# A change to a kernel

A Trainium2 kernel in raw Bass. Each change is traced through the code before it is run; then its result is given, and at the end why.

## The inputs

From the reference program:

~~~python
kernel_name = 'mk_adaln_ffn_d2_seqx_r8_b8cb38'
~~~

The reference program's inputs, by name, type and shape:

~~~text
x: float32 [8, 128, 512]
itok_B_3_7: int32 [8]
itok_B_2_6: int32 [8]
L0_cond_weight: float32 [8, 512, 512]
L0_ffn_gate_q: int32 [1792, 512]
L0_ffn_gate_absmax: float32 [14336]
L0_ffn_up_q: int32 [1792, 512]
L0_ffn_up_absmax: float32 [14336]
L0_ffn_down_q: int32 [512, 1792]
L0_ffn_down_absmax: float32 [14336]
L1_cond_W_gate: float32 [1376, 512]
L1_cond_W_up: float32 [1376, 512]
L1_cond_W_down: float32 [512, 1376]
L1_cond_A_gate: float32 [1, 16, 16, 512]
L1_cond_B_gate: float32 [1, 16, 1376, 16]
L1_cond_A_up: float32 [1, 16, 16, 512]
L1_cond_B_up: float32 [1, 16, 1376, 16]
L1_cond_A_down: float32 [1, 16, 16, 1376]
L1_cond_B_down: float32 [1, 16, 512, 16]
L1_ffn_w_gate: float32 [256, 512]
L1_ffn_s_wgate: float32 [256]
L1_ffn_w_up: float32 [256, 512]
L1_ffn_s_wup: float32 [256]
L1_ffn_w_down: float32 [512, 256]
L1_ffn_s_wdown: float32 [512]
L1_ffn_inv_gate: float32 [512]
L1_ffn_inv_up: float32 [512]
L1_ffn_inv_inter: float32 [256]
~~~

## The kernel

This version passes the check below. Parts that the changes do not touch are left out, as marked.

~~~python
from contextlib import ExitStack
import concourse.bass as bass
from concourse import mybir
ALU = mybir.AluOpType
ACT = mybir.ActivationFunctionType
AX_X = mybir.AxisListType.X
F32 = mybir.dt.float32
F32R = mybir.dt.float32r
BF16 = mybir.dt.bfloat16
I32 = mybir.dt.int32
I8 = mybir.dt.int8
P = 128
B, S, H = 8, 128, 512
T = B * S
HK = H // P
HALF = T // 2
M0 = 1792
MT = M0 // P
F1 = 1376
FT = -(-F1 // P)
FLAST = F1 - (FT - 1) * P
I1 = 256
IK = I1 // P
RANK = 16
R2 = 2 * RANK
LSTACK = 3 * R2
GU = HK * 2 * P
DM = MT // 2
DN = DM * P
NG = MT
ND = 2 * HK
HI, LO = 0, 1
QMAX = 127.0
ROUND = 12582912.0
P_LINES = [(0.08134990185499191, -0.0017696022987365723), (0.09180294722318649, -0.02929653413593769),
           (0.12190717458724976, -0.16882604360580444), (0.2770431637763977, -1.2163453102111816)]
N_LINES = [(0.30380722880363464, 1.1266505718231201), (0.1301555633544922, 0.12570476531982422),
           (0.09966795146465302, 0.014562471769750118), (0.09105003625154495, 0.0)]
LINES = 2 * len(P_LINES) - 1
LUTS = 7
RING = 4
def build(nc, x_t, ids0, ids1, cond_w, nf_gu_q, nf_gu_s, nf_dn_q, nf_dn_s, w1_gu, w1_gu_last, w1_dn,
          lora_a, lora_b, lora_ad, lora_bd, wq_gu, wq_dn, rows, ident, rank_mask, batch_mask, out):
    n_exp0, n_exp1 = cond_w.shape[0], lora_a.shape[0]
    lora_sel = nc.dram_tensor("lora_sel", (R2, FT, B, P), F32, kind="Internal").ap()
    x1_tok = nc.dram_tensor("x1_tok", (B, P, H), F32, kind="Internal").ap()
    with ExitStack() as ctx:
        base = -(-nc.sbuf_base // 64) * 64
        top = [base]
        def region(nbytes):
            at = top[0]
            top[0] += nbytes
            return at
        def at(name, offset, shape, dt):
            return nc.alloc_sbuf_tensor_at(name, shape, dt, offset=offset)
        def sem(name):
            return ctx.enter_context(nc.semaphore(name))
        r_wide = region(28672 * 4)
        r_mid = region(8192 * 4)
        r_ring = region(4096 * 4)
        r_stage = region(4096 * 4)
        r_xs = region(2048 * 4)
        r_lut = region(5120 * 4)
        r_idx = region(2048)
        x_f = at("x_f", r_wide, [P, 4, HK, S], F32)
        cond_f = at("cond_f", r_wide + 2048 * 4, [P, 4, HK, H], F32)
# ... lines 67 to 92 left out
        td_blocks = at("td_blocks", o_tail + 1024 * 4, [P, T], F32)
        wqd_split = at("wqd_split", o_tail + 2048 * 4, [P, 2, IK, H], F32R)
        wqg_split = at("wqg_split", r_ring, [P, 2, HK, 2 * I1], F32R)
        consts = at("consts", r_lut, [P, 9 * I1], F32)
        q_t = at("q_t", r_lut + 2560 * 4, [P, 2, HK, P], F32R)
        qi_t = at("qi_t", r_lut + 4608 * 4, [P, IK, P], F32R)
        x2b = at("x2b", r_xs, [P, H], BF16)
        xsm = at("xsm", r_xs + 256 * 4, [P, 2, H], F32)
        q_b = at("q_b", r_xs + 1280 * 4, [P, 2, H], BF16)
        bd_all = at("bd_all", r_idx, [P, H], F32)
        gu_f = at("gu_f", r_stage + 1024 * 4, [P, 2, I1], F32)
        it_f = at("it_f", r_stage + 1536 * 4, [P, I1], F32)
        it_b = at("it_b", r_stage + 1792 * 4, [P, I1], BF16)
        qi_b = at("qi_b", r_stage + 1920 * 4, [P, I1], BF16)
        x1_res = at("x1_res", r_stage + 2048 * 4, [P, 2, H], F32)
        res = at("res", r_stage + 3072 * 4, [P, 2, H], F32)
        ident_f = at("ident_f", region(P * 4), [P, P], F32)
        ident_b = at("ident_b", region(P * 2), [P, P], BF16)
        mask = at("mask", region(32), [P, 2], F32)
        quant = at("quant", region(64), [P, 2, 3], F32)
        quant_i = at("quant_i", region(32), [P, 2, 3], F32)
        batch_of = at("batch_of", region(32), [P, B], F32)
        keep = at("keep", region(32), [P, 2, 2], F32)
        ids_sb = at("ids_sb", region(64), [1, 2 * B], I32)
        ps = ctx.enter_context(nc.psum_tensor("ps", [P, 8, 512], F32))
        ps_b = [ps[:, i, :].bitcast(BF16) for i in range(8)]
        inv_gu = consts[:, 0:2 * H]
        inv_it = consts[:, 1024:1024 + I1]
        s_gu = consts[:, 1280:1280 + 2 * I1]
        s_dn = consts[:, 1792:1792 + H]
        ids_in = sem("ids_in")
        ident_in = sem("ident_in")
        mask_in = sem("mask_in")
        x_in = [sem(f"x_in{i}") for i in range(2)]
        cond_in = [sem(f"cond_in{i}") for i in range(4)]
        nf_in = [sem(f"nf_in{i}") for i in range(RING)]
# ... lines 129 to 139 left out
        pe_t, t_scaled, t_hi, t_lo = sem("pe_t"), sem("t_scaled"), sem("t_hi"), sem("t_lo")
        pe_x1, x1_out = sem("pe_x1"), sem("x1_out")
        x1_stored = [sem(f"x1_stored{i}") for i in range(4)]
        w1_in = [sem(f"w1_in{i}") for i in range(2)]
        w1hi, w1lo, bhi, blo = sem("w1hi"), sem("w1lo"), sem("bhi"), sem("blo")
        pe_f = sem("pe_f")
        fsilu, fmul, fhi, flo = sem("fsilu"), sem("fmul"), sem("fhi"), sem("flo")
        wd_in = [sem(f"wd_in{i}") for i in range(3)]
        wdhi, wdlo = sem("wdhi"), sem("wdlo")
        wq_in = [sem(f"wq_in{i}") for i in range(2)]
        wqhi, wqlo = sem("wqhi"), sem("wqlo")
        rows_in = sem("rows_in")
        ad_in, bd_in = sem("ad_in"), sem("bd_in")
        adhi, adlo = sem("adhi"), sem("adlo")
        pe_td, td_cp, pe_main, x2b_done = sem("pe_td"), sem("td_cp"), sem("pe_main"), sem("x2b_done")
        qsteps, pe_tq, qt_cp = sem("qsteps"), sem("pe_tq"), sem("qt_cp")
        pe_g, gsteps, g_scaled, g_silu = sem("pe_g"), sem("gsteps"), sem("g_scaled"), sem("g_silu")
        qi_done, pe_ti, qit_cp, pe_out = sem("qi_done"), sem("pe_ti"), sem("qit_cp"), sem("pe_out")
        x1_back = [sem(f"x1_back{i}") for i in range(2)]
        isteps, fsteps, res_done = sem("isteps"), sem("fsteps"), sem("res_done")
        stored = [sem(f"stored{i}") for i in range(2)]
        def wd(f, hl):
            if f < 2:
                return wd_early[:, f, hl, :]
            return wd_late[:, f - 2, hl, :] if f < FT - 1 else wd_last[0:FLAST, hl, :]
        def frows(f):
            return P if f < FT - 1 else FLAST
        def chunk(n, c):
            return slice(c * n // 2, (c + 1) * n // 2)
        QS = 14
        GS = 9
        block = ctx.enter_context(nc.Block())
        @block.sync
        def _(sp):
            def nf_load(q_src, s_src, u, w):
                sp.dma_start(chunk_q[:, u, 0:w], q_src).then_inc(nf_in[u], 16)
                for half in range(2):
                    sp.dma_start(chunk_f[64 * half:64 * half + 64, u, 512:512 + w],
                                 s_src[half:half + 1, :].to_broadcast([64, w])).then_inc(nf_in[u], 16)
            def one(i):
                return bass.ds(i, 1)
            def gu_load(j, c, u):
                w = GU // 2
                cols = slice(c * w, (c + 1) * w)
                if isinstance(j, int):
                    nf_load(nf_gu_q[j, :, cols], nf_gu_s[j, :, cols], u, w)
                else:
                    nf_load(nf_gu_q[one(j), :, cols].rearrange("a p n -> (a p) n"),
                            nf_gu_s[one(j), :, cols].rearrange("a p n -> (a p) n"), u, w)
            sp.dma_start(ids_sb[:, 0:B], ids0).then_inc(ids_in, 16)
            sp.dma_start(ids_sb[:, B:], ids1).then_inc(ids_in, 16)
            for b in range(B):
# ... lines 192 to 199 left out
                if b in (0, 1, 4, 5):
                    g = b if b < 2 else b - 2
                    gu_load(g // 2, g % 2, g)
            sp.dma_start(ident_f[:], ident).then_inc(ident_in, 16)
# ... lines 204 to 238 left out
            def w1_load(j, slot, w_src, width):
                sp.dma_start(stage[:, slot, 0:HK * 2 * width], w_src).then_inc(w1_in[slot], 16)
                for g in range(3):
                    if width == P:
                        src = lora_sel[:, one(j)] if not isinstance(j, int) else lora_sel[:, j:j + 1]
                        sp.dma_start(stage[R2 * g:R2 * g + R2, slot, GU:2 * GU],
                                     src.rearrange("r a b f -> r (a b f)")).then_inc(w1_in[slot], 16)
                    else:
                        sp.dma_start(stage[R2 * g:R2 * g + R2, slot, GU:GU + B * width].rearrange("r (b f) -> r b f", b=B),
                                     lora_sel[:, FT - 1, :, 0:width]).then_inc(w1_in[slot], 16)
# ... lines 249 to 279 left out
            for i in range(4):
                sp.wait_ge(x1_stored[i], 16 * (B // 4))
            sp.dma_start(consts[:, :], rows.to_broadcast([P, 9 * I1])).then_inc(rows_in, 16)
            sp.wait_ge(wdlo, 4)
            sp.dma_start(stage[:, 1, 0:2 * H].rearrange("p (t n) -> p t n", t=2),
# ... lines 285 to 291 left out
            for b in range(2):
                sp.dma_start(x1_res[:, b % 2, :], x1_tok[b]).then_inc(x1_back[b % 2], 16)
            for b in range(B):
                if b >= 2:
                    sp.wait_ge(res_done, b - 1)
                    sp.dma_start(out[b - 2], res[:, b % 2, :]).then_inc(stored[b % 2], 16)
                    sp.dma_start(x1_res[:, b % 2, :], x1_tok[b]).then_inc(x1_back[b % 2], 16)
            for b in range(B - 2, B):
                sp.wait_ge(res_done, b + 1)
                sp.dma_start(out[b], res[:, b % 2, :]).then_inc(stored[b % 2], 16)
            for i in range(2):
                sp.wait_ge(stored[i], 16 * (B // 2))
        @block.gpsimd
        def _(pool):
            def nf_split(j, slot, n, c):
                g = 2 * j + c
# ... lines 308 to 311 left out
                cols = chunk(n, c)
                pool.wait_ge(luts, LUTS * (g + 1))
                pool.tensor_tensor(whole, code, scale, ALU.mult).then_inc(scaled, 1)
                if c == 0 and (not isinstance(j, int) or j >= 2):
                    if isinstance(j, int) and j >= NG + 2:
                        pool.wait_ge(pe_dn, j - NG - 1)
                    else:
                        pool.wait_ge(pe_gu, 2 * (j - 1))
                pool.tensor_tensor(w_split[:, slot, HI, cols], code, scale, ALU.mult).then_inc(scaled, 1)
                pool.wait_ge(scaled, 2 * (g + 1))
                pool.tensor_tensor(w_split[:, slot, LO, cols], whole, w_split[:, slot, HI, cols].bitcast(F32),
                                   ALU.subtract).then_inc(split, 1)
            def h_lo(j, slot, t):
                n = 2 * j + t
                cols = slice(t * HALF, (t + 1) * HALF)
                hj = h_split[:, j, :, :] if isinstance(j, int) else h_split[:, bass.ds(j, 1), :, :].rearrange("p a h n -> p (a h) n")
                pool.wait_ge(hhi, n + 1)
                pool.tensor_tensor(hj[:, LO, cols], xs[:, slot, cols], hj[:, HI, cols].bitcast(F32),
                                   ALU.subtract).then_inc(hsplit, 1)
            def x1_lo(o, t):
                cols = slice(t * HALF, (t + 1) * HALF)
                x1 = xs[:, o % 2, cols] if o < HK - 1 else x1_f[:, o, cols]
                pool.wait_ge(x1hi, 2 * o + t + 1)
                pool.tensor_tensor(x1_split[:, LO, o, cols], x1, x1_split[:, HI, o, cols].bitcast(F32),
                                   ALU.subtract).then_inc(x1lo, 1)
            for j in range(2):
                nf_split(j, j, GU, 0)
                nf_split(j, j, GU, 1)
            with pool.Fori(1, NG // 2) as i:
                for par in range(2):
                    j = 2 * i + par
# ... lines 343 to 354 left out
                    x1_lo(o - 2, 1)
                nf_split(NG + 2 * o, 0, DN, 1)
                nf_split(NG + 2 * o + 1, 1, DN, 0)
                nf_split(NG + 2 * o + 1, 1, DN, 1)
                x1_lo(o - 1, 0)
            x1_lo(HK - 2, 1)
            o = HK - 1
            for t in range(2):
                cols = slice(t * HALF, (t + 1) * HALF)
                pool.wait_ge(x1add, 2 * o + t + 1)
                pool.tensor_scalar(x1_split[:, HI, o, cols], x1_f[:, o, cols], 1.0, 0.0, ALU.mult,
                                   ALU.add).then_inc(x1hi, 1)
                if t == 0:
                    pool.wait_ge(a_wide_done, 1)
                x1_lo(o, t)
        @block.scalar
        def _(act):
            def nf_lines(j, slot, n, c):
                g = 2 * j + c
                first = isinstance(j, int) and g < 1
                w = n // 2
                r = chunk_f[:, 2 * slot + c, 0:w]
                act.wait_ge(r_ready, g + 1)
                def line(dst, coef, free):
                    if free is not None and not first:
                        act.wait_ge(luts, LUTS * (g - 1) + free)
                    act.activation(dst, r, ACT.Copy, scale=coef[0], bias=coef[1]).then_inc(lines, 1)
                if not isinstance(j, int) or g >= 2:
                    act.wait_ge(split, g - 1)
                line(lut_p[:, c, 0:w], P_LINES[0], None)
                line(line_p[:, 0, 0:w], P_LINES[1], 1)
                line(lut_n[:, c, 0:w], N_LINES[0], None)
                line(line_p[:, 1, 0:w], P_LINES[2], 3)
                line(line_n[:, 0, 0:w], N_LINES[1], 4)
                line(line_p[:, 2, 0:w], P_LINES[3], 5)
                line(line_n[:, 1, 0:w], N_LINES[2], 6)
            def h_silu(j, par):
                for t in range(2):
                    n = 2 * j + t
                    act.wait_ge(pe_gu, n + 1)
                    if t == 0 and (not isinstance(j, int) or j >= 2):
                        act.wait_ge(hsplit, 2 * (j - 1))
                    act.activation(xs[:, par, t * HALF:(t + 1) * HALF], ps[:, 4 * par + 2 * t, :],
                                   ACT.Silu).then_inc(silu, 1)
            def copy(dst, src):
                return act.activation(dst, src, ACT.Copy)
            def h_hi(j, par):
                hj = h_split[:, j, :, :] if isinstance(j, int) else \
                    h_split[:, bass.ds(j, 1), :, :].rearrange("p a h n -> p (a h) n")
                for t in range(2):
                    cols = slice(t * HALF, (t + 1) * HALF)
                    act.wait_ge(hmul, 2 * j + t + 1)
                    copy(hj[:, HI, cols], xs[:, par, cols]).then_inc(hhi, 1)
            def y_hi(b):
                act.wait_ge(pe_y, b + 1)
                copy(y_split[:, HI, :, b * S:(b + 1) * S],
                     ps[:, b, :].rearrange("p (o s) -> p o s", o=HK)).then_inc(yhi, 1)
            nf_lines(0, 0, GU, 0)
            nf_lines(0, 0, GU, 1)
# ... lines 414 to 453 left out
            def w1_hi(j, par, width):
                act.wait_ge(w1_in[par], w1_fill(j, par))
                if not isinstance(j, int) or j >= 2:
                    act.wait_ge(pe_f, 2 * (j - 1))
                n = HK * 2 * width
                copy(w_split[:, par, HI, 0:n], stage[:, par, 0:n]).then_inc(w1hi, 1)
                if isinstance(j, int) and j < 2:
                    act.wait_ge(pe_dn, ND)
                copy(b_stack[0:LSTACK, par, :, 0:width],
                     stage[0:LSTACK, par, GU:GU + B * width].rearrange("r (b f) -> r b f", b=B)).then_inc(bhi, 1)
            def w1_fill(j, par):
                return 64 * (j // 2 + 1) if isinstance(j, int) else 32 * (j - par) + 64
            def f_silu(j, par, rows_):
                for t in range(2):
                    act.wait_ge(pe_f, 2 * j + t + 1)
                    if t == 0 and (not isinstance(j, int) or j >= 2):
                        act.wait_ge(flo, 2 * (j - 1))
                        act.wait_ge(fhi, 2 * (j - 1))
                    act.activation(xs[0:rows_, par, t * HALF:(t + 1) * HALF], ps[0:rows_, 4 - 4 * par + 2 * t, :],
                                   ACT.Silu).then_inc(fsilu, 1)
            def f_hi(j, par, rows_):
                aj = act_split[0:rows_, j, :, :] if isinstance(j, int) else \
                    act_split[0:rows_, bass.ds(j, 1), :, :].rearrange("p a h n -> p (a h) n")
                for t in range(2):
                    act.wait_ge(fmul, 2 * j + t + 1)
                    cols = slice(t * HALF, (t + 1) * HALF)
                    copy(aj[:, HI, cols], xs[0:rows_, par, cols]).then_inc(fhi, 1)
# ... lines 481 to 483 left out
            for t in range(2):
                cols = slice(t * HALF, (t + 1) * HALF)
                act.wait_ge(pe_t, t + 1)
                for g in range(2):
                    act.activation(t_sel[0:LSTACK, g, cols], ps[0:LSTACK, t, :], ACT.Copy,
                                   scale=mask[0:LSTACK, g:g + 1]).then_inc(t_scaled, 1)
                act.wait_ge(t_scaled, 2 * (t + 1))
# ... lines 491 to 508 left out
            def wd_hi(f):
                fill = f // 4
                act.wait_ge(wd_in[fill], 32 if fill == 2 else 16)
                r = frows(f)
                copy(wd(f, HI), stage[0:r, (fill + 1) % 2, (f % 4) * H:(f % 4 + 1) * H]).then_inc(wdhi, 1)
# ... lines 514 to 520 left out
                if j == FT - 2:
                    act.wait_ge(pe_f, 2 * FT)
                    for f in range(2, 6):
                        wd_hi(f)
            for f in range(6, FT):
                wd_hi(f)
            act.wait_ge(wq_in[0], 16)
            copy(wqg_split[:, HI].rearrange("p k n -> p (k n)"), stage[:, 0, :]).then_inc(wqhi, 1)
            act.wait_ge(wq_in[1], 16)
            copy(wqd_split[:, HI].rearrange("p k n -> p (k n)"), stage[:, 1, 0:IK * H]).then_inc(wqhi, 1)
            for b in range(1, B + 3):
                if b <= B:
                    act.wait_ge(pe_main, b)
                    if b >= 2:
                        act.wait_ge(qsteps, QS * (b - 1))
                    copy(x2b[:], ps[:, (b - 1) % 2, :]).then_inc(x2b_done, 1)
                if 3 <= b:
                    act.wait_ge(pe_ti, b - 2)
                    if b >= 4:
                        act.wait_ge(pe_out, b - 3)
                    copy(qi_t[:].rearrange("p k s -> p (k s)"), ps_b[5][:, 0:IK * P]).then_inc(qit_cp, 1)
                if b <= B:
                    for g in range(2):
                        act.wait_ge(pe_tq, 2 * b - 1 + g)
                        if b >= 2:
                            act.wait_ge(pe_g, 2 * b - 3 + g)
                        else:
                            act.wait_ge(pe_td, 1)
                        copy(q_t[:, g].rearrange("p k s -> p (k s)"),
                             ps_b[2 + g][:, 0:HK * P]).then_inc(qt_cp, 1)
                if 2 <= b <= B + 1:
                    act.wait_ge(g_scaled, b - 1)
                    act.activation(gu_f[:, 0, :], gu_f[:, 0, :], ACT.Silu).then_inc(g_silu, 1)
        @block.vector
        def _(dve):
            def nf_r(slot, c, w, fill):
                u = 2 * slot + c
                dve.wait_ge(nf_in[u], 48 * fill)
                dve.tensor_scalar(chunk_f[:, u, 0:w], chunk_q[:, u, 0:w], -7.0, None, ALU.add).then_inc(r_ready, 1)
            def nf_lut(j, slot, n, c, n2, fill=None, between=None):
                g = 2 * j + c
                w = n // 2
                p_, n_ = lut_p[:, c, 0:w], lut_n[:, c, 0:w]
                r = chunk_f[:, 2 * slot + c, 0:w]
                dve.wait_ge(lines, LINES * g + 2)
                dve.scalar_tensor_tensor(out=p_, in0=p_, scalar=0.0, in1=line_p[:, 0, 0:w], op0=ALU.max,
                                         op1=ALU.max).then_inc(luts, 1)
                dve.wait_ge(lines, LINES * g + 3)
                dve.scalar_tensor_tensor(out=n_, in0=r, scalar=N_LINES[3][0], in1=n_, op0=ALU.mult,
                                         op1=ALU.min).then_inc(luts, 1)
                if between is not None:
                    h_mul(between, slot, 1)
                for k in range(1, 3):
                    dve.wait_ge(lines, LINES * g + 2 + 2 * k)
                    dve.wait_ge(luts, LUTS * g + 2 * k - 1)
                    dve.tensor_tensor(p_, p_, line_p[:, k, 0:w], ALU.max).then_inc(luts, 1)
                    dve.wait_ge(lines, LINES * g + 3 + 2 * k)
                    dve.wait_ge(luts, LUTS * g + 2 * k)
                    dve.tensor_tensor(n_, n_, line_n[:, k - 1, 0:w], ALU.min).then_inc(luts, 1)
                if n2:
                    nf_r(1 - slot, c, n2 // 2, (j + 1) // 2 + 1 if fill is None else fill)
                dve.wait_ge(luts, LUTS * g + 6)
                dve.scalar_tensor_tensor(out=p_, in0=n_, scalar=0.0, in1=p_, op0=ALU.min, op1=ALU.add).then_inc(luts, 1)
            def h_mul(j, par, t):
                cols = slice(t * HALF, (t + 1) * HALF)
                dve.wait_ge(silu, 2 * j + t + 1)
                dve.tensor_tensor(xs[:, par, cols], xs[:, par, cols], ps[:, 4 * par + 2 * t + 1, :],
                                  ALU.mult).then_inc(hmul, 1)
            def sub(dst, whole, hi):
                return dve.tensor_tensor(dst, whole, hi.bitcast(F32), ALU.subtract)
            nf_r(0, 0, GU // 2, 1)
            nf_r(0, 1, GU // 2, 1)
            def y_lo(b):
                dve.wait_ge(yhi, b + 1)
                tok = slice(b * S, (b + 1) * S)
                sub(y_split[:, LO, :, tok], ps[:, b, :].rearrange("p (o s) -> p o s", o=HK),
                    y_split[:, HI, :, tok]).then_inc(ylo, 1)
# ... lines 598 to 622 left out
            def x1_add(o, par):
                for t in range(2):
                    cols = slice(t * HALF, (t + 1) * HALF)
                    dve.wait_ge(pe_dn, 2 * (o + 1))
                    dve.wait_ge(x_in[par], 16 * (o // 2 + 1))
                    x1 = xs[:, par, cols] if o < HK - 1 else x1_f[:, o, cols]
                    dve.tensor_tensor(x1, xs[:, par, cols], ps[:, 2 * o + t, :], ALU.add).then_inc(x1add, 1)
            for o in range(1, HK):
                more = DN if o < HK - 1 else 0
# ... lines 632 to 637 left out
            for o in range(HK - 1):
                dve.wait_ge(x1lo, 2 * (o + 1))
                dve.tensor_tensor(x1_f[:, o, :], x1_split[:, HI, o, :].bitcast(F32), x1_split[:, LO, o, :].bitcast(F32),
                                  ALU.add).then_inc(x1_back_f, 1)
            x1_add(HK - 1, (HK - 1) % 2)
            def w1_lo(j, par, width):
                n = HK * 2 * width
                dve.wait_ge(w1hi, j + 1)
                sub(w_split[:, par, LO, 0:n], stage[:, par, 0:n], w_split[:, par, HI, 0:n]).then_inc(w1lo, 1)
                mid = slice(R2, 2 * R2)
                dve.wait_ge(bhi, j + 1)
                sub(b_stack[mid, par, :, 0:width],
                    stage[mid, par, GU:GU + B * width].rearrange("r (b f) -> r b f", b=B),
                    b_stack[mid, par, :, 0:width]).then_inc(blo, 1)
            def f_mul(j, par, rows_):
                for t in range(2):
                    cols = slice(t * HALF, (t + 1) * HALF)
                    dve.wait_ge(fsilu, 2 * j + t + 1)
                    dve.tensor_tensor(xs[0:rows_, par, cols], xs[0:rows_, par, cols],
                                      ps[0:rows_, 5 - 4 * par + 2 * t, :], ALU.mult).then_inc(fmul, 1)
            def f_lo(j, par, rows_):
                aj = act_split[0:rows_, j, :, :] if isinstance(j, int) else \
                    act_split[0:rows_, bass.ds(j, 1), :, :].rearrange("p a h n -> p (a h) n")
                for t in range(2):
                    cols = slice(t * HALF, (t + 1) * HALF)
                    dve.wait_ge(fhi, 2 * j + t + 1)
                    sub(aj[:, LO, cols], xs[0:rows_, par, cols], aj[:, HI, cols]).then_inc(flo, 1)
            for b in range(B):
                dve.wait_ge(pe_x1, b + 1)
                if b >= 4:
                    dve.wait_ge(x1_stored[b % 4], 16 * (b // 4))
                dve.tensor_copy(x1_cp[:, b % 4, :], ps[:, b, :]).then_inc(x1_out, 1)
            w1_lo(0, 0, P)
            w1_lo(1, 1, P)
# ... lines 672 to 690 left out
            def wd_lo(f):
                fill = f // 4
                dve.wait_ge(wdhi, f + 1)
                r = frows(f)
                sub(wd(f, LO), stage[0:r, (fill + 1) % 2, (f % 4) * H:(f % 4 + 1) * H], wd(f, HI)).then_inc(wdlo, 1)
# ... lines 696 to 704 left out
            for f in range(6, FT):
                wd_lo(f)
            dve.wait_ge(mask_in, 32)
            dve.wait_ge(pe_td, 1)
            for t in range(2):
                own = batch_of[:, 4 * t:4 * t + 4].rearrange("p (b a) -> p b a", a=1).to_broadcast([P, 4, S])
                dve.tensor_tensor(td_blocks[:, t * HALF:(t + 1) * HALF].rearrange("p (b s) -> p b s", b=4),
                                  ps[:, 2 + t, :].rearrange("p (b s) -> p b s", b=4), own, ALU.mult).then_inc(td_cp, 1)
            dve.wait_ge(wqhi, 1)
            sub(wqg_split[:, LO].rearrange("p k n -> p (k n)"), stage[:, 0, :],
                wqg_split[:, HI].rearrange("p k n -> p (k n)")).then_inc(wqlo, 1)
            dve.wait_ge(wqhi, 2)
            sub(wqd_split[:, LO].rearrange("p k n -> p (k n)"), stage[:, 1, 0:IK * H],
                wqd_split[:, HI].rearrange("p k n -> p (k n)")).then_inc(wqlo, 1)
            def q_step(b, k, g, done):
                if k > 0:
                    dve.wait_ge(qsteps, done)
                row = xsm[:, g, :]
                scale, inverse = keep[:, b % 2, g:g + 1], quant[:, g, 1:2]
                if k == 0:
                    step = dve.tensor_tensor(row, x2b[:], inv_gu[:, g * H:(g + 1) * H], ALU.mult)
                elif k == 1:
                    step = dve.tensor_reduce(quant[:, g, 0:1], row, AX_X, ALU.max, apply_absolute_value=True)
                elif k == 2:
                    if b >= 2:
                        dve.wait_ge(gsteps, GS * (b - 2) + 2)
                    step = dve.tensor_scalar(scale, quant[:, g, 0:1], 1.0 / QMAX, 1e-8, ALU.mult, ALU.max)
                elif k == 3:
                    step = dve.reciprocal(inverse, scale)
                elif k == 4:
                    step = dve.tensor_scalar(row, row, inverse, QMAX, ALU.mult, ALU.min)
                elif k == 5:
                    step = dve.tensor_scalar(row, row, -QMAX, ROUND, ALU.max, ALU.add)
                else:
                    if b >= 1:
                        dve.wait_ge(pe_tq, 2 * b - 1 + g)
                    step = dve.tensor_scalar(q_b[:, g, :], row, -ROUND, None, ALU.add)
                step.then_inc(qsteps, 1)
            def quantise(b):
                n0 = QS * b
                dve.wait_ge(x2b_done, b + 1)
                if b < B - 1:
                    for k in range(QS // 2):
                        for g in range(2):
                            q_step(b, k, g, n0 + 2 * k - 1 + g)
                else:
                    for g in range(2):
                        for k in range(QS // 2):
                            q_step(b, k, g, n0 + QS // 2 * g + k)
            def inter(b):
                n0 = GS * b
                dve.wait_ge(qsteps, QS * (b + 1))
                for g in range(2):
                    dve.wait_ge(pe_g, 2 * b + g + 1)
                    step = dve.scalar_tensor_tensor(out=gu_f[:, g, :], in0=ps[:, 4 + 3 * g, 0:I1],
                                                   scalar=keep[:, b % 2, g:g + 1], in1=s_gu[:, g * I1:(g + 1) * I1],
                                                   op0=ALU.mult, op1=ALU.mult)
                    step.then_inc(gsteps, 1)
                    if g == 0:
                        dve.wait_ge(gsteps, n0 + 1)
                        dve.engine_nop().then_inc(g_scaled, 1)
                dve.wait_ge(gsteps, n0 + 2)
                dve.wait_ge(g_silu, b + 1)
                dve.tensor_tensor(gu_f[:, 0, :], gu_f[:, 0, :], gu_f[:, 1, :], ALU.mult).then_inc(gsteps, 1)
                dve.wait_ge(gsteps, n0 + 3)
                dve.tensor_scalar(it_b[:], gu_f[:, 0, :], 10.0, -10.0, ALU.min, ALU.max).then_inc(gsteps, 1)
                dve.wait_ge(gsteps, n0 + 4)
                dve.tensor_tensor(it_f[:], it_b[:], inv_it, ALU.mult).then_inc(gsteps, 1)
                dve.wait_ge(gsteps, n0 + 5)
                if b >= 2:
                    dve.wait_ge(res_done, b - 1)
                dve.tensor_reduce(quant_i[:, b % 2, 0:1], it_f[:], AX_X, ALU.max, apply_absolute_value=True).then_inc(gsteps, 1)
                dve.wait_ge(gsteps, n0 + 6)
                dve.tensor_scalar(quant_i[:, b % 2, 1:2], quant_i[:, b % 2, 0:1], 1.0 / QMAX, 1e-8, ALU.mult, ALU.max).then_inc(gsteps, 1)
                dve.wait_ge(gsteps, n0 + 7)
                dve.reciprocal(quant_i[:, b % 2, 2:3], quant_i[:, b % 2, 1:2]).then_inc(gsteps, 1)
                dve.wait_ge(gsteps, n0 + 8)
                dve.tensor_scalar(it_f[:], it_f[:], quant_i[:, b % 2, 2:3], QMAX, ALU.mult, ALU.min).then_inc(gsteps, 1)
                dve.wait_ge(gsteps, n0 + 9)
                dve.tensor_scalar(it_f[:], it_f[:], -QMAX, ROUND, ALU.max, ALU.add).then_inc(isteps, 1)
                dve.wait_ge(isteps, b + 1)
                if b >= 1:
                    dve.wait_ge(pe_ti, b)
                dve.tensor_scalar(qi_b[:], it_f[:], -ROUND, None, ALU.add).then_inc(qi_done, 1)
            def final(b):
                dve.wait_ge(pe_out, b + 1)
                dve.wait_ge(x1_back[b % 2], 16 * (b // 2 + 1))
                if b >= 2:
                    dve.wait_ge(stored[b % 2], 16 * (b // 2))
                dve.scalar_tensor_tensor(out=res[:, b % 2, :], in0=ps[:, 6, :], scalar=quant_i[:, b % 2, 1:2], in1=s_dn,
                                         op0=ALU.mult, op1=ALU.mult).then_inc(fsteps, 1)
                dve.wait_ge(fsteps, b + 1)
                dve.tensor_tensor(res[:, b % 2, :], res[:, b % 2, :], x1_res[:, b % 2, :], ALU.add).then_inc(res_done, 1)
            dve.wait_ge(rows_in, 16)
            for b in range(1, B + 3):
                if 0 < b <= B:
                    quantise(b - 1)
                if 2 <= b < B + 2:
                    inter(b - 2)
                if 3 <= b:
                    final(b - 3)
        @block.tensor
        def _(pe):
            PASSES = [(HI, HI), (HI, LO), (LO, HI)]
            def gate_up(w, src, bank0, width, done, lora=None, halves=(0, 1)):
                for t in halves:
                    for g in range(2):
                        for k in range(HK):
                            for n, (hw, hx) in enumerate(PASSES):
                                c = (2 * k + g) * width
                                mm = pe.matmul(ps[0:width, bank0 + 2 * t + g, :], w[:, hw, c:c + width],
                                               src[:, hx, k, t * HALF:(t + 1) * HALF],
                                               start=(k == 0 and n == 0),
                                               stop=(lora is None and k == HK - 1 and n == 2))
                    if lora is not None:
                        pe.wait_ge(t_hi, t + 1)
                        pe.wait_ge(t_lo, t + 1)
                        for g in range(2):
                            for i in range(B // 2):
                                b = t * B // 2 + i
                                mm = pe.matmul(ps[0:width, bank0 + 2 * t + g, i * S:(i + 1) * S],
                                               b_stack[0:LSTACK, lora, b, 0:width],
                                               t_stack[0:LSTACK, g, b * S:(b + 1) * S],
                                               start=False, stop=(i == B // 2 - 1))
                    mm.then_inc(done, 1)
            def y_batches(i):
                for u in range(4):
                    pe.wait_ge(cond_in[u], 32 * i + 32)
                    for o in range(HK):
                        for k in range(HK):
                            mm = pe.matmul(ps[:, 4 * i + u, o * S:(o + 1) * S], cond_f[:, u, k, o * P:(o + 1) * P],
                                           x_f[:, u, k, :], start=(k == 0), stop=(k == HK - 1))
                    mm.then_inc(pe_y, 1)
            def nf_unit(j, par, freed, halves=(0, 1)):
                pe.wait_ge(split, 2 * (j + 1))
                if freed:
                    pe.wait_ge(hmul, 2 * (j - 1))
                gate_up(w_split[:, par], y_split, 4 * par, P, pe_gu, halves=halves)
# ... lines 843 to 849 left out
            with pe.Fori(1, NG // 2) as i:
                for par in range(2):
                    nf_unit(2 * i + par, par, True)
            with pe.Fori(0, HK) as o:
                for mh in range(2):
                    d = 2 * o + mh
                    pe.wait_ge(split, 2 * (NG + 1) + 2 * d)
                    if mh == 0:
                        pe.wait_ge(hmul, 2 * NG - 2)
                        pe.wait_ge(hsplit, 2 * (NG - 1))
                    else:
                        pe.wait_ge(hmul, 2 * NG)
                        pe.wait_ge(hsplit, 2 * NG)
                    for t in range(2):
                        bank = bass.ds(2 * o + t, 1)
                        for m in range(DM):
                            for n, (hw, hx) in enumerate(PASSES):
                                mm = pe.matmul(ps[:, bank, :].rearrange("p a n -> p (a n)"),
# ... lines 868 to 870 left out
                                               stop=(mh == 1 and m == DM - 1 and n == 2))
                    mm.then_inc(pe_dn, 1)
            pe.wait_ge(ident_in, 16)
            pe.wait_ge(x1_back_f, HK - 1)
            def x1_to_tokens(b, tiles):
                for o in tiles:
                    mm = pe.transpose(ps[:, b, o * P:(o + 1) * P], x1_f[:, o, b * S:(b + 1) * S], ident_f[:])
                return mm
# ... lines 879 to 881 left out
            for b in range(B):
                x1_to_tokens(b, range(HK - 1 if b < 6 else 0, HK)).then_inc(pe_x1, 1)
            pe.wait_ge(a_wide_done, 1)
            for b in range(B):
# ... lines 886 to 891 left out
                if b % 4 == 3:
                    mm.then_inc(pe_t, 1)
            pe.wait_ge(x1lo, 2 * HK)
            def ffn_unit(j, par, width, freed):
                pe.wait_ge(w1hi, j + 1)
                pe.wait_ge(w1lo, j + 1)
                pe.wait_ge(bhi, j + 1)
                pe.wait_ge(blo, j + 1)
                if freed:
                    pe.wait_ge(fmul, 2 * (j - 1))
                gate_up(w_split[:, par], x1_split, 4 - 4 * par, width, pe_f, lora=par)
# ... lines 903 to 910 left out
            def main(b, fs):
                for f in fs:
                    r = frows(f)
                    if b == 0:
                        pe.wait_ge(wdhi, f + 1)
                        pe.wait_ge(wdlo, f + 1)
                    for n, (ha, hw) in enumerate(PASSES):
                        pe.matmul(ps[:, b % 2, :], act_split[0:r, f, ha, b * S:(b + 1) * S], wd(f, hw),
                                  start=(f == 0 and n == 0), stop=False)
            pe.wait_ge(adlo, 1)
            pe.wait_ge(fmul, 2 * (FT - 1))
            for f in range(FT):
# ... lines 923 to 925 left out
                for t in range(2):
                    for n, (hw, ha) in enumerate(PASSES):
                        mm = pe.matmul(ps[:, 2 + t, :], ad_split[0:r, hw, f, :],
                                       act_split[0:r, f, ha, t * HALF:(t + 1) * HALF],
                                       start=(f == 0 and n == 0), stop=(f == FT - 1 and n == 2))
            mm.then_inc(pe_td, 1)
            for b in range(B + 3):
                if b < B:
                    if b >= 2:
                        pe.wait_ge(x2b_done, b - 1)
                    if b == 0:
                        pe.wait_ge(fmul, 2 * FT)
                    main(b, range(0, 4))
                if 3 <= b:
# ... lines 940 to 942 left out
                    for k in range(IK):
                        mm = pe.transpose(ps_b[5][:, k * P:(k + 1) * P], qi_b[:, k * P:(k + 1) * P], ident_b[:])
                    mm.then_inc(pe_ti, 1)
                if b < B:
                    main(b, range(4, 9))
                if 0 < b <= B:
                    pe.wait_ge(ident_done, 1)
                    for g in range(2):
                        lead = 0 if g == 1 else 1 if b < B else QS // 2
                        pe.wait_ge(qsteps, QS * b - lead)
                        if b >= 2:
                            pe.wait_ge(qt_cp, 2 * b - 3 + g)
                        for k in range(HK):
                            mm = pe.transpose(ps_b[2 + g][:, k * P:(k + 1) * P],
                                              q_b[:, g, k * P:(k + 1) * P], ident_b[:])
                        mm.then_inc(pe_tq, 1)
                if b < B:
                    main(b, range(9, FT))
                    if b == 0:
                        pe.wait_ge(td_cp, 2)
                        pe.wait_ge(bd_in, 16 * B)
                    pe.matmul(ps[:, b % 2, :], td_blocks[:, b * S:(b + 1) * S], bd_all[:], start=False,
                              stop=True).then_inc(pe_main, 1)
                if 3 <= b:
                    pe.wait_ge(qit_cp, b - 2)
                    if b >= 4:
                        pe.wait_ge(res_done, b - 3)
                    pe.wait_ge(wqlo, 2)
                    for k in range(IK):
                        for hl in range(2):
                            mm = pe.matmul(ps[:, 6, :], qi_t[:, k, :], wqd_split[:, hl, k, :],
                                           start=(k == 0 and hl == 0), stop=(k == IK - 1 and hl == 1))
                    mm.then_inc(pe_out, 1)
                if 0 < b <= B:
                    pe.wait_ge(wqlo, 2)
                    if b >= 2:
                        pe.wait_ge(gsteps, GS * (b - 2) + 2)
                    for g in range(2):
                        pe.wait_ge(qt_cp, 2 * b - 1 + g)
                        cols = slice(g * I1, (g + 1) * I1)
                        for k in range(HK):
                            for hl in range(2):
                                mm = pe.matmul(ps[:, 4 + 3 * g, 0:I1], q_t[:, g, k, :], wqg_split[:, hl, k, cols],
                                               start=(k == 0 and hl == 0), stop=(k == HK - 1 and hl == 1))
                        mm.then_inc(pe_g, 1)
def kernel(**inputs):
    import numpy as np
# ... lines 990 to 992 left out
    def gate_up_units(gate, up, width):
        parts = [w.reshape(-1, width, HK, P).transpose(0, 3, 2, 1) for w in (gate, up)]
        return np.stack(parts, axis=3).reshape(-1, P, HK * 2 * width)
    def lora_pair(gate, up):
        return np.concatenate([gate, up], axis=-1)
    full = (FT - 1) * P
    scale_parts = [v[n].reshape(MT, P, HK, 2).transpose(0, 3, 2, 1) for n in ("L0_ffn_gate_absmax", "L0_ffn_up_absmax")]
# ... lines 1000 to 1039 left out
    for name, a in arrays.items():
        a = np.ascontiguousarray(a)
        feed[f"in_{name}"] = a
        aps.append(nc.dram_tensor(f"in_{name}", a.shape, mybir.dt.from_np(a.dtype), kind="ExternalInput").ap())
    aps.append(nc.dram_tensor("out_0", (B, S, H), F32, kind="ExternalOutput").ap())
# ... lines 1045 to 1048 left out
~~~

## The check

Each version is built for the chip and then run in the instruction-level simulator with its race detector on. The run must end, and the outputs must be finite and agree with the reference within bounds. A version can fail by a data race, a semaphore race, a deadlock, NaN or inf, wrong values, a read of memory that it has not written, or a refusal by the build. The simulator fills memory that was never written with NaN and refuses most reads of bytes that still belong to an earlier tile. The race detector takes semaphore waits and drains, with what follows from them, as order. Queue order serves between TensorE's matmuls and transposes, except in the row-tile case below; on another engine it does not order a compute instruction's write after an earlier compute instruction's read, whatever the distance. It also counts as data races, when nothing orders them, two engines on one PSUM bank and 32-partition quadrant, reads included; two matmuls from different row tiles of one tiling mode into one bank and quadrant; and two Pool instructions in which different Q7 cores both read or both write the same 16 partitions, the cores being counted from each operand's start partition. A wait on an engine's compute instruction covers its earlier compute instructions. Most reads of SBUF or PSUM bytes last written under another tensor's name are refused, padding included.

## Change 1, to the kernel above

~~~diff
--- before.py
+++ after.py
@@ -152,7 +152,7 @@
         ad_in, bd_in = sem("ad_in"), sem("bd_in")
         adhi, adlo = sem("adhi"), sem("adlo")
         pe_td, td_cp, pe_main, x2b_done = sem("pe_td"), sem("td_cp"), sem("pe_main"), sem("x2b_done")
-        qsteps, pe_tq, qt_cp = sem("qsteps"), sem("pe_tq"), sem("qt_cp")
+        up_smoothed, qsteps, pe_tq, qt_cp = sem("up_smoothed"), sem("qsteps"), sem("pe_tq"), sem("qt_cp")
         pe_g, gsteps, g_scaled, g_silu = sem("pe_g"), sem("gsteps"), sem("g_scaled"), sem("g_silu")
         qi_done, pe_ti, qit_cp, pe_out = sem("qi_done"), sem("pe_ti"), sem("qit_cp"), sem("pe_out")
         x1_back = [sem(f"x1_back{i}") for i in range(2)]
@@ -162,11 +162,13 @@
             if f < 2:
                 return wd_early[:, f, hl, :]
             return wd_late[:, f - 2, hl, :] if f < FT - 1 else wd_last[0:FLAST, hl, :]
+        def out_bank(b):
+            return 6 if b < B - 2 else b % 2
         def frows(f):
             return P if f < FT - 1 else FLAST
         def chunk(n, c):
             return slice(c * n // 2, (c + 1) * n // 2)
-        QS = 14
+        QS = 13
         GS = 9
         block = ctx.enter_context(nc.Block())
         @block.sync
@@ -367,6 +369,18 @@
                 if t == 0:
                     pool.wait_ge(a_wide_done, 1)
                 x1_lo(o, t)
+            pool.wait_ge(rows_in, 16)
+            for b in range(B + 3):
+                if b < B:
+                    pool.wait_ge(x2b_done, b + 1)
+                    if b >= 1:
+                        pool.wait_ge(qsteps, QS * b)
+                    pool.tensor_tensor(xsm[:, 1, :], x2b[:], inv_gu[:, H:], ALU.mult).then_inc(up_smoothed, 1)
+                if 3 <= b < B + 2:
+                    i = b - 3
+                    pool.wait_ge(fsteps, i + 1)
+                    pool.wait_ge(x1_back[i % 2], 16 * (i // 2 + 1))
+                    pool.tensor_tensor(res[:, i % 2, :], res[:, i % 2, :], x1_res[:, i % 2, :], ALU.add).then_inc(res_done, 1)
         @block.scalar
         def _(act):
             def nf_lines(j, slot, n, c):
@@ -533,6 +547,7 @@
                     act.wait_ge(pe_main, b)
                     if b >= 2:
                         act.wait_ge(qsteps, QS * (b - 1))
+                        act.wait_ge(up_smoothed, b - 1)
                     copy(x2b[:], ps[:, (b - 1) % 2, :]).then_inc(x2b_done, 1)
                 if 3 <= b:
                     act.wait_ge(pe_ti, b - 2)
@@ -717,12 +732,14 @@
             sub(wqd_split[:, LO].rearrange("p k n -> p (k n)"), stage[:, 1, 0:IK * H],
                 wqd_split[:, HI].rearrange("p k n -> p (k n)")).then_inc(wqlo, 1)
             def q_step(b, k, g, done):
-                if k > 0:
+                if k == 1 and g == 1:
+                    dve.wait_ge(up_smoothed, b + 1)
+                elif k > 0:
                     dve.wait_ge(qsteps, done)
                 row = xsm[:, g, :]
                 scale, inverse = keep[:, b % 2, g:g + 1], quant[:, g, 1:2]
                 if k == 0:
-                    step = dve.tensor_tensor(row, x2b[:], inv_gu[:, g * H:(g + 1) * H], ALU.mult)
+                    step = dve.tensor_tensor(row, x2b[:], inv_gu[:, 0:H], ALU.mult)
                 elif k == 1:
                     step = dve.tensor_reduce(quant[:, g, 0:1], row, AX_X, ALU.max, apply_absolute_value=True)
                 elif k == 2:
@@ -743,14 +760,15 @@
             def quantise(b):
                 n0 = QS * b
                 dve.wait_ge(x2b_done, b + 1)
+                q_step(b, 0, 0, None)
                 if b < B - 1:
-                    for k in range(QS // 2):
+                    for k in range(1, 7):
                         for g in range(2):
-                            q_step(b, k, g, n0 + 2 * k - 1 + g)
+                            q_step(b, k, g, n0 + max(1, 2 * k - 2 + g))
                 else:
                     for g in range(2):
-                        for k in range(QS // 2):
-                            q_step(b, k, g, n0 + QS // 2 * g + k)
+                        for k in range(1, 7):
+                            q_step(b, k, g, n0 + k + 6 * g)
             def inter(b):
                 n0 = GS * b
                 dve.wait_ge(qsteps, QS * (b + 1))
@@ -772,7 +790,7 @@
                 dve.tensor_tensor(it_f[:], it_b[:], inv_it, ALU.mult).then_inc(gsteps, 1)
                 dve.wait_ge(gsteps, n0 + 5)
                 if b >= 2:
-                    dve.wait_ge(res_done, b - 1)
+                    dve.wait_ge(fsteps, b - 1)
                 dve.tensor_reduce(quant_i[:, b % 2, 0:1], it_f[:], AX_X, ALU.max, apply_absolute_value=True).then_inc(gsteps, 1)
                 dve.wait_ge(gsteps, n0 + 6)
                 dve.tensor_scalar(quant_i[:, b % 2, 1:2], quant_i[:, b % 2, 0:1], 1.0 / QMAX, 1e-8, ALU.mult, ALU.max).then_inc(gsteps, 1)
@@ -788,21 +806,28 @@
                 dve.tensor_scalar(qi_b[:], it_f[:], -ROUND, None, ALU.add).then_inc(qi_done, 1)
             def final(b):
                 dve.wait_ge(pe_out, b + 1)
-                dve.wait_ge(x1_back[b % 2], 16 * (b // 2 + 1))
                 if b >= 2:
                     dve.wait_ge(stored[b % 2], 16 * (b // 2))
-                dve.scalar_tensor_tensor(out=res[:, b % 2, :], in0=ps[:, 6, :], scalar=quant_i[:, b % 2, 1:2], in1=s_dn,
-                                         op0=ALU.mult, op1=ALU.mult).then_inc(fsteps, 1)
-                dve.wait_ge(fsteps, b + 1)
-                dve.tensor_tensor(res[:, b % 2, :], res[:, b % 2, :], x1_res[:, b % 2, :], ALU.add).then_inc(res_done, 1)
+                dve.scalar_tensor_tensor(out=res[:, b % 2, :], in0=ps[:, out_bank(b), :], scalar=quant_i[:, b % 2, 1:2],
+                                         in1=s_dn, op0=ALU.mult, op1=ALU.mult).then_inc(fsteps, 1)
+                if b == B - 1:
+                    dve.wait_ge(x1_back[b % 2], 16 * (b // 2 + 1))
+                    dve.wait_ge(fsteps, b + 1)
+                    dve.wait_ge(res_done, b)
+                    dve.tensor_tensor(res[:, b % 2, :], res[:, b % 2, :], x1_res[:, b % 2, :], ALU.add).then_inc(res_done, 1)
             dve.wait_ge(rows_in, 16)
-            for b in range(1, B + 3):
-                if 0 < b <= B:
-                    quantise(b - 1)
-                if 2 <= b < B + 2:
+            for b in range(1, B):
+                quantise(b - 1)
+                if 2 <= b:
                     inter(b - 2)
-                if 3 <= b:
+                if 3 <= b < B - 1:
                     final(b - 3)
+            quantise(B - 1)
+            final(B - 4)
+            inter(B - 2)
+            inter(B - 1)
+            for b in range(B - 3, B):
+                final(b)
         @block.tensor
         def _(pe):
             PASSES = [(HI, HI), (HI, LO), (LO, HI)]
@@ -965,12 +990,12 @@
                               stop=True).then_inc(pe_main, 1)
                 if 3 <= b:
                     pe.wait_ge(qit_cp, b - 2)
-                    if b >= 4:
-                        pe.wait_ge(res_done, b - 3)
+                    if 4 <= b < B + 1:
+                        pe.wait_ge(fsteps, b - 3)
                     pe.wait_ge(wqlo, 2)
                     for k in range(IK):
                         for hl in range(2):
-                            mm = pe.matmul(ps[:, 6, :], qi_t[:, k, :], wqd_split[:, hl, k, :],
+                            mm = pe.matmul(ps[:, out_bank(b - 3), :], qi_t[:, k, :], wqd_split[:, hl, k, :],
                                            start=(k == 0 and hl == 0), stop=(k == IK - 1 and hl == 1))
                     mm.then_inc(pe_out, 1)
                 if 0 < b <= B:
~~~

### Trace

1. The diff, hunk by hunk.
 - Semaphore `up_smoothed` is new.
 - `out_bank(b)` gives PSUM bank 6 for b 0 to 5, bank 0 for b=6 and bank 1 for b=7. `QS` goes from 14 to 13.
 - Pool gains a tail: it writes `xsm[:, 1, :]` for each b, and for i=0..6 it adds `x1_res` into `res`, raising `res_done`.
 - ScalarE gains a wait on `up_smoothed` before it overwrites `x2b`.
 - `q_step` on VectorE keeps the k=0 step for g=0 only. Step k=1, g=1 waits on `up_smoothed`.
 - `quantise` has new step counts.
 - `inter` waits `fsteps, b - 1` where it waited `res_done, b - 1` before it rewrites `quant_i`.
 - `final` reads `out_bank(b)`, and only b=7 does its own addition.
 - The VectorE driver loop is reordered at its end.
 - The output matmul on TensorE uses `out_bank(b - 3)` and waits `fsteps` for 4 <= b < 9.

2. Are the new step counts consistent? One k=0 step plus 6 x 2 gives 13. For b<7 the order is k0g0 (1), k1g0 (2), k1g1 (3), k2g0 (4), and so on.
 - k2g0 waits n0+2, which is k1g0; k2g1 waits n0+3, which is k1g1; k3g0 waits n0+4, which is k2g0. k6g0 is step 12 and k6g1 is step 13.
 - TensorE waits `QS * b - lead` with lead 1 for g=0, so step 12. That matches.
 - For b=7, g=0 takes steps 1 to 7 and g=1 takes 8 to 13. Lead `QS // 2` = 6 gives step 7, which is k6g0. k2g1 waits n0+8, which is k1g1. The counts hold.

3. Can the Pool write to `xsm[:, 1, :]` collide? At b=0 Pool waits `rows_in, 16` and `x2b_done, 1`, so `inv_gu` and `x2b` are written. At b=3 it waits `qsteps, 39`, which covers every VectorE read of row 1 for batch 2. VectorE reads row 1 only after `up_smoothed, b + 1`. ScalarE rewrites `x2b` only after `qsteps, QS * (b - 1)` and `up_smoothed, b - 1`, so both readers are covered. The bytes of `xsm` share `r_xs` with earlier data; `x2b` itself is rewritten in that region first, and `x2b_done, 1` follows `pe_main`. Some earlier waits on that chain are in left-out lines.

4. Does the Pool addition race with anything? For i=0, `pool.wait_ge(fsteps, i + 1)` orders it after the VectorE write of `res`, and `x1_back[0] >= 16` after the load. The SP queue stores `out[0]` and refills `x1_res[:, 0, :]` only after `res_done, 1`. `final(2)` rewrites `res` slot 0 after `stored[0] >= 16`, which follows that store.
 `res_done` has two incrementing engines. VectorE increments it only for b=7, after `dve.wait_ge(res_done, b)` with b=7, hence after all seven Pool increments. Its values therefore rise in one order.

5. Does Pool's in-order tail block the others? At b=3 Pool smooths batch 3, then waits `fsteps, 1`, supplied by `final(0)` in VectorE iteration 3. VectorE needs `up_smoothed, 3` for `quantise(2)`, which Pool gave at b=2. In iteration 4 `quantise(3)` needs `up_smoothed, 4`, raised at Pool b=3 ahead of the addition. At Pool b=7, smoothing follows addition 3, which needs `fsteps` 4; `final(3)` ran in VectorE iteration 6. No cycle arises here.

6. Does the output bank change hold? At TensorE b=8 the matmul for batch 5 uses bank 6 after `fsteps, 5`, which is `final(4)`. At b=9 batch 6 uses bank 0, last filled by `main(6)` and copied out by ScalarE before `x2b_done` 7. `qit_cp, 7` comes from ScalarE's iteration 9, after that copy, and a wait covers its earlier instructions. At b=10 batch 7 uses bank 1 after `qit_cp, 8`, likewise later than the copy of batch 7. Bank 6 still holds batch 5, so the three outputs can coexist.

7. Does the reordered VectorE tail meet its own waits? `final` is the only increment of `fsteps`, once per call.
 - Loop b=1..7: `final(b - 3)` runs under `3 <= b < B - 1`, that is b=3, 4, 5, 6. That is `final(0)` to `final(3)`, `fsteps` = 4.
 - Inside it `inter(2)` in iteration 4 waits `fsteps, 1`, met in iteration 3. `inter(5)` in iteration 7 waits `fsteps, 4`, met in iteration 6.
 - Then `quantise(7)` and `final(B - 4)` = `final(4)`: `fsteps` = 5. `final(4)` needs `pe_out, 5`, TensorE iteration 7, which waits `fsteps, 4`; that is met.
 - `inter(6)` reaches `dve.wait_ge(fsteps, b - 1)` with 5. Met exactly.
 - `inter(7)` reaches the same line with b - 1 = 6. Only five `final` calls precede it.

8. Could the sixth increment come from elsewhere? Pool and TensorE only wait on `fsteps`. The sixth comes from `final(5)`, the first call of `for b in range(B - 3, B)`, written after `inter(B - 1)` on the same VectorE queue. That queue is strict FIFO by the Trainium skill page on PSUM, so `final(5)` cannot overtake the wait. Even if `pe_out` reaches 6, the instruction that would raise `fsteps` lies behind the blocked one.

 The wait is not a spurious one: `quant_i[:, b % 2, ...]` has two slots, and `inter(7)` would rewrite slot 1, whose scale `final(5)` has yet to read. The first five VectorE `gsteps` of `inter(7)` complete, and then the queue stops.

9. What follows? `qi_done` stays at 7, so batch 7 never gets its transpose. Pool waits for ever on `fsteps, 6` for i=5, and the SP queue on `res_done, 6`. Nothing breaks the chain.

10. Weighing: the stall in `inter(7)` is certain on every schedule, since it compares a fixed count of 5 with 6. The accesses checked in steps 3, 4 and 6 show no unordered pair before that point, and no operand looks refusable. The forecast is a hang late in the last batch, on VectorE.

Verdict before the run: it deadlocks (chance of passing: 2 in 100).

### Result

The version deadlocked.

~~~text
DeadlockException: Deadlock detected!
simulate(): machine quiescent with 10 timeline(s) still parked — deadlock:
  Core 0: DVE waits for an instruction of its own.
  The program has branches, so an instruction said to be still to come may never run.
  Core 0: DVE is stuck at I-3567 (TensorReduce, kernel.py:794): fsteps (Sem196) is 5 and must be >= 6. DVE I-3581 (TensorScalarPtr, kernel.py:811) would add 1, but comes 8 instructions after this wait, on the same engine; 2 more instructions would add to it.
  Core 0: PL is stuck at I-1241 (EventSemaphore, just before kernel.py:383): fsteps (Sem196) is 5 and must be >= 6. DVE I-3581 (TensorScalarPtr, kernel.py:811) would add 1, but comes 8 instructions after I-3567, where DVE is stuck; 2 more instructions would add to it.
  Core 0: ACT is stuck at I-2151 (EventSemaphore, just before kernel.py:414): pe_ti (Sem190) is 7 and must be >= 8. PE I-5261 (Matmult, kernel.py:969) would add 1, but comes 2 instructions after I-5259, where PE is stuck.
  Core 0: PE is stuck at I-5259 (EventSemaphore, just before kernel.py:969): qi_done (Sem189) is 7 and must be >= 8. DVE I-3578 (TensorScalarPtr, kernel.py:806) would add 1, but comes 6 instructions after I-3567, where DVE 
~~~

## Trying a fix

Steps 7 and 8 found this: kernel.py:794 is the `fsteps` wait of `inter(7)`, stuck at 5 of 6, and I-3581 at line 811 is `final(5)`. A repair must place `final(5)` before `inter(7)` and keep the guard on `quant_i` slot 1.

~~~diff
--- before.py
+++ after.py
@@ -826,6 +826,7 @@
             final(B - 4)
             inter(B - 2)
+            final(B - 3)
             inter(B - 1)
-            for b in range(B - 3, B):
+            for b in range(B - 2, B):
                 final(b)
         @block.tensor
~~~

`final(5)` now raises `fsteps` to 6 before `inter(7)` asks for it. Its own needs, `pe_out` 6 and `stored[1]` 32, rest on `inter(5)`, `quantise(7)`, `fsteps` 5 and `res_done` 4, none on `inter(7)`. Pool's addition 5 then releases the store and reload for `final(7)`. Banks 0, 1 and 6 keep their users. The remaining risk is a race in left-out lines that the hang hid. Chance of passing: 93 in 100.

The patched version passed the check.

The run confirms that the cycle is gone and shows no race behind it; it is no run on a chip. The patch cures the fault and keeps the wait on slot 1. "A repair must place `final(5)` before `inter(7)`" is too strong: more `quant_i` slots in a wider region, with a matching wait, would also do. It gives up running `inter(7)` ahead of `final(5)`; the output banks stay.

## Why change 1 failed

The rule comes from the code and the Trainium skill's PSUM page: VectorE's queue is strict FIFO, so it cannot pass a wait whose increment it issues later itself.

In the first kernel `inter(7)` ran in iteration 9, after `final(5)` in iteration 8, so the `res_done` count of 6 that it then waited for could be reached.

A chip would hang too: only `final` raises `fsteps`, and the sixth call lies behind the wait, so the wait can never be met.

The trace in hindsight. Step 7 decided it, by setting the five `final` calls against the count that `inter(7)` waits for; step 8 closed it by finding `final(5)` behind the wait. Its count of five `gsteps` before the stop also holds: two scaled products, the product, the clamp and `it_f`. Step 9's Pool and `qi_done` values match the message; its SP wait on `res_done, 6` is not in the visible part. The patched version leaves the Pool tail, the output banks and the new step counts unaltered, so the simulator found no race in what steps 2 to 6 closed. Step 3 leaned on left-out lines for the earlier users of `r_xs`.

To carry over. When calls on one in-order engine are reordered, recount each semaphore which that engine both raises and waits on at every call in the new order. If a consumer is moved behind a later producer, check that the buffer has enough slots for the results now outstanding.
